# Construction of the B-row selector `pick_b` moved from the Pool engine to the Vector engine in the hand-scheduled Mamba block

A Trainium2 kernel in raw Bass, reviewed for correctness before it was run.

## The reference

~~~python
import numpy as np
import jax
import jax.numpy as jnp
def _softmax(x, axis=-1):
    return jax.nn.softmax(x, axis=axis)
def _gelu(x):
    return jax.nn.gelu(x, approximate=True)
def _silu(x):
    return jax.nn.silu(x)
def _sigmoid(x):
    return jax.nn.sigmoid(x)
def _layernorm(x, axis=-1, eps=1e-05):
    m = jnp.mean(x, axis=axis, keepdims=True)
    v = jnp.var(x, axis=axis, keepdims=True)
    return (x - m) / jnp.sqrt(v + eps)
def _scatter_add(tgt, idx, src, axis=0):
    return tgt.at[idx].add(src)
def _segment_sum(src, seg, n):
    return jax.ops.segment_sum(src, seg, n)
kernel_name = 'mk_cond_seq_d1_seqx_r4_dcbb06'
def setup_inputs(seed: int=0):
    np.random.seed(seed)
    _w = jnp.asarray
    def _rec_inputs():
        import jax
        import jax.numpy as jnp
        _rk = jax.random.key(seed)
        x = -0.0002928 + 1 * jax.random.normal(jax.random.fold_in(_rk, 1), (4, 512, 256), jnp.float32)
        _lenS = 512 - jax.random.randint(jax.random.fold_in(_rk, 7), (4,), 0, max(1, 512 // 4) + 1, jnp.int32)
        _lenS2 = 512 - jax.random.randint(jax.random.fold_in(_rk, 8), (4,), 0, max(1, 512 // 4) + 1, jnp.int32)
        cond_2048 = 0.0061147 + 1.02565 * jax.random.normal(jax.random.fold_in(_rk, 11), (4, 512), jnp.float32)
        return (x, cond_2048)
    x, cond_2048 = _rec_inputs()
    def _L0_cond_setup():
        import jax, jax.numpy as jnp
        import numpy as np
        D = 256
        DI = 512
        N = 16
        DT_RANK = 64
        D_CONV = 4
        EPS = 1e-05
        def _layernorm(x, g, b):
            mu = jnp.mean(x, axis=-1, keepdims=True)
            var = jnp.mean((x - mu) ** 2, axis=-1, keepdims=True)
            return (x - mu) * jax.lax.rsqrt(var + EPS) * g + b
        def _mamba(xn, in_proj_w, conv_w, conv_b, x_proj_w, dt_proj_w, dt_proj_b, A_log, D_param, out_proj_w):
            b, sl, _ = xn.shape
            xz = jnp.einsum('bsd,ed->bse', xn, in_proj_w)
            x_in, z = jnp.split(xz, 2, axis=-1)
            xt = jnp.transpose(x_in, (0, 2, 1))
            u = jax.lax.conv_general_dilated(xt, conv_w[:, None, :], (1,), [(D_CONV - 1, 0)], feature_group_count=DI, dimension_numbers=('NCH', 'OIH', 'NCH')) + conv_b[None, :, None]
            u = jax.nn.silu(jnp.transpose(u, (0, 2, 1)))
            x_dbl = jnp.einsum('bsd,ed->bse', u, x_proj_w)
            dt_r, B, C = jnp.split(x_dbl, [DT_RANK, DT_RANK + N], axis=-1)
            dt = jax.nn.softplus(jnp.einsum('bsr,dr->bsd', dt_r, dt_proj_w) + dt_proj_b)
            A = -jnp.exp(A_log)
            def step(h, inp):
                dt_t, B_t, C_t, u_t = inp
                dA = jnp.exp(dt_t[:, :, None] * A)
                h = h * dA + (dt_t * u_t)[:, :, None] * B_t[:, None, :]
                y = jnp.einsum('bdn,bn->bd', h, C_t)
                return (h, y)
            seq = (jnp.transpose(dt, (1, 0, 2)), jnp.transpose(B, (1, 0, 2)), jnp.transpose(C, (1, 0, 2)), jnp.transpose(u, (1, 0, 2)))
            h0 = jnp.zeros((b, DI, N), xn.dtype)
            _, ys = jax.lax.scan(step, h0, seq)
            y = jnp.transpose(ys, (1, 0, 2)) + u * D_param
            y = y * jax.nn.silu(z)
            return jnp.einsum('bsd,ed->bse', y, out_proj_w)
        key = jax.random.key(seed)
        ks = jax.random.split(key, 16)
        s = lambda fan: 1.0 / np.sqrt(fan)
        inp = {'x': jax.random.normal(ks[0], (2, 512, D), jnp.float32), 'c': jax.random.normal(ks[1], (2, 2 * D), jnp.float32), 'ln_g': jnp.ones((D,), jnp.float32), 'ln_b': jnp.zeros((D,), jnp.float32), 'ada_w': jax.random.normal(ks[2], (3 * D, 2 * D), jnp.float32) * s(2 * D), 'ada_b': jnp.zeros((3 * D,), jnp.float32), 'in_proj_w': jax.random.normal(ks[3], (2 * DI, D), jnp.float32) * s(D), 'conv_w': jax.random.normal(ks[4], (DI, D_CONV), jnp.float32) * s(D_CONV), 'conv_b': jnp.zeros((DI,), jnp.float32), 'x_proj_w': jax.random.normal(ks[5], (DT_RANK + 2 * N, DI), jnp.float32) * s(DI), 'dt_proj_w': jax.random.normal(ks[6], (DI, DT_RANK), jnp.float32) * s(DT_RANK), 'dt_proj_b': jax.random.uniform(ks[7], (DI,), jnp.float32, -4.0, -2.0), 'A_log': jnp.tile(jnp.log(jnp.arange(1, N + 1, dtype=jnp.float32)), (DI, 1)), 'D_param': jnp.ones((DI,), jnp.float32), 'out_proj_w': jax.random.normal(ks[8], (D, DI), jnp.float32) * s(DI)}
        return inp
    _L0_cond_all = _L0_cond_setup()
    _L0_cond_in = {k: v for k, v in _L0_cond_all.items() if k in ('ln_g', 'ln_b', 'ada_w', 'ada_b', 'in_proj_w', 'conv_w', 'conv_b', 'x_proj_w', 'dt_proj_w', 'dt_proj_b', 'A_log', 'D_param', 'out_proj_w')}
    del _L0_cond_all
    return {'x': x, 'cond_2048': cond_2048, 'L0_cond_ln_g': _L0_cond_in['ln_g'], 'L0_cond_ln_b': _L0_cond_in['ln_b'], 'L0_cond_ada_w': _L0_cond_in['ada_w'], 'L0_cond_ada_b': _L0_cond_in['ada_b'], 'L0_cond_in_proj_w': _L0_cond_in['in_proj_w'], 'L0_cond_conv_w': _L0_cond_in['conv_w'], 'L0_cond_conv_b': _L0_cond_in['conv_b'], 'L0_cond_x_proj_w': _L0_cond_in['x_proj_w'], 'L0_cond_dt_proj_w': _L0_cond_in['dt_proj_w'], 'L0_cond_dt_proj_b': _L0_cond_in['dt_proj_b'], 'L0_cond_A_log': _L0_cond_in['A_log'], 'L0_cond_D_param': _L0_cond_in['D_param'], 'L0_cond_out_proj_w': _L0_cond_in['out_proj_w']}
def reference(x, cond_2048, L0_cond_ln_g, L0_cond_ln_b, L0_cond_ada_w, L0_cond_ada_b, L0_cond_in_proj_w, L0_cond_conv_w, L0_cond_conv_b, L0_cond_x_proj_w, L0_cond_dt_proj_w, L0_cond_dt_proj_b, L0_cond_A_log, L0_cond_D_param, L0_cond_out_proj_w):
    import jax
    import jax.numpy as jnp
    def _L0_cond_ref(x, c, ln_g, ln_b, ada_w, ada_b, in_proj_w, conv_w, conv_b, x_proj_w, dt_proj_w, dt_proj_b, A_log, D_param, out_proj_w):
        import jax, jax.numpy as jnp
        import numpy as np
        D = 256
        DI = 512
        N = 16
        DT_RANK = 64
        D_CONV = 4
        EPS = 1e-05
        def _layernorm(x, g, b):
            mu = jnp.mean(x, axis=-1, keepdims=True)
            var = jnp.mean((x - mu) ** 2, axis=-1, keepdims=True)
            return (x - mu) * jax.lax.rsqrt(var + EPS) * g + b
        def _mamba(xn, in_proj_w, conv_w, conv_b, x_proj_w, dt_proj_w, dt_proj_b, A_log, D_param, out_proj_w):
            b, sl, _ = xn.shape
            xz = jnp.einsum('bsd,ed->bse', xn, in_proj_w)
            x_in, z = jnp.split(xz, 2, axis=-1)
            xt = jnp.transpose(x_in, (0, 2, 1))
            u = jax.lax.conv_general_dilated(xt, conv_w[:, None, :], (1,), [(D_CONV - 1, 0)], feature_group_count=DI, dimension_numbers=('NCH', 'OIH', 'NCH')) + conv_b[None, :, None]
            u = jax.nn.silu(jnp.transpose(u, (0, 2, 1)))
            x_dbl = jnp.einsum('bsd,ed->bse', u, x_proj_w)
            dt_r, B, C = jnp.split(x_dbl, [DT_RANK, DT_RANK + N], axis=-1)
            dt = jax.nn.softplus(jnp.einsum('bsr,dr->bsd', dt_r, dt_proj_w) + dt_proj_b)
            A = -jnp.exp(A_log)
            def step(h, inp):
                dt_t, B_t, C_t, u_t = inp
                dA = jnp.exp(dt_t[:, :, None] * A)
                h = h * dA + (dt_t * u_t)[:, :, None] * B_t[:, None, :]
                y = jnp.einsum('bdn,bn->bd', h, C_t)
                return (h, y)
            seq = (jnp.transpose(dt, (1, 0, 2)), jnp.transpose(B, (1, 0, 2)), jnp.transpose(C, (1, 0, 2)), jnp.transpose(u, (1, 0, 2)))
            h0 = jnp.zeros((b, DI, N), xn.dtype)
            _, ys = jax.lax.scan(step, h0, seq)
            y = jnp.transpose(ys, (1, 0, 2)) + u * D_param
            y = y * jax.nn.silu(z)
            return jnp.einsum('bsd,ed->bse', y, out_proj_w)
        ada = jnp.einsum('bc,ec->be', jax.nn.silu(c), ada_w) + ada_b
        shift, scale, gate = jnp.split(ada, 3, axis=1)
        xn = _layernorm(x, ln_g, ln_b)
        xn = xn * (1.0 + scale[:, None, :]) + shift[:, None, :]
        x_ssm = _mamba(xn, in_proj_w, conv_w, conv_b, x_proj_w, dt_proj_w, dt_proj_b, A_log, D_param, out_proj_w)
        return x + gate[:, None, :] * x_ssm
    x = _L0_cond_ref(x, cond_2048, L0_cond_ln_g, L0_cond_ln_b, L0_cond_ada_w, L0_cond_ada_b, L0_cond_in_proj_w, L0_cond_conv_w, L0_cond_conv_b, L0_cond_x_proj_w, L0_cond_dt_proj_w, L0_cond_dt_proj_b, L0_cond_A_log, L0_cond_D_param, L0_cond_out_proj_w)
    return x
_drawn_inputs = setup_inputs
def setup_inputs(seed=0):
    import zlib
    import numpy as np
    out = dict(_drawn_inputs(seed))
    spreads = {'L0_cond_ln_g': (1.0, 0.2),
     'L0_cond_ln_b': (0.0, 0.1),
     'L0_cond_ada_b': (0.0, 0.1),
     'L0_cond_conv_b': (0.0, 0.1),
     'L0_cond_D_param': (1.0, 0.2)}
    factors = {}
    for name, (base, spread) in spreads.items():
        noise = np.random.default_rng([zlib.crc32(name.encode()), seed]).standard_normal(out[name].shape)
        drawn = base * np.exp(spread * noise) if base else spread * noise
        out[name] = jnp.asarray(drawn.astype(out[name].dtype))
    for name, factor in factors.items():
        out[name] = (out[name] * factor).astype(out[name].dtype)
    return out
~~~

## The kernel before

This version failed with a data race:

~~~text
RaceCondition: Serialization hazard (Pool instruction with Q7 core 0 reading SBUF partitions 64-79 then Pool instruction with Q7 core 4 reading SBUF partitions 64-79): the earlier instruction is Pool instruction #10 and engine Pool is only synchronized with Pool instructions through #9 when the current instruction issues; two Q7 cores both reading, or both writing, the same 16 SBUF partitions at the same time can corrupt data and hang the Pool engine (seen on trn2 hardware). Make the Pool engine wait for the earlier instruction's completion before it issues the current one.
Earlier instruction:
I-293 :  PL TensorCopy wait:S[ident_ready]>=3 out=[dt.float32@pick_b_set+8192:[[128, 32], [1, 128]]] in=[dt.float32@ident_set+8256:[[128, 32], [0, 128]]]  update:S[pick_ready]++1
Current instruction:
I-295 :  PL TensorTensor wait:S[ln_step]>=3 out=[dt.float32@rstd_set:[[4, 128], [1, 4]]] in=[dt.float32@var_eps_set:[[4, 128], [1, 4]], dt.float32@minus_half_set:[[4, 128], [1, 4]]] op=AluOpType.pow  update:S[rstd_ready]++1
~~~

~~~python
import concourse.bass as bass
from concourse import mybir
from contextlib import ExitStack
def mamba_block(nc, x_rows, x_cols, c_cols, vectors, ada_w, in_x_w, in_z_w, x_proj_w, dt_proj_w, out_w, out_cols):
    F32 = mybir.dt.float32
    ALU = mybir.AluOpType
    ACT = mybir.ActivationFunctionType
    P = 128
    BATCHES, T, D = x_rows.shape
    DC = D // P
    KT = T // P
    DI = in_x_w.shape[2]
    C = DI // P
    E_DBL = x_proj_w.shape[2]
    R = dt_proj_w.shape[0] - 1
    N = (E_DBL - R) // 2
    TAPS = 4
    CC = c_cols.shape[1]
    EA = ada_w.shape[2] // P
    EPS = 1e-5
    U = N * C
    at = {}
    col = 0
    for name, width in (("ln_g", DC), ("ln_b", DC), ("ada_b", EA), ("conv_w", C * TAPS), ("conv_b", C),
                        ("d_param", C), ("a_log", C * N)):
        at[name] = col
        col += width
    VCOLS = col
    LAG = 5
    RA, RH, RP = 4, 4, LAG + 2
    RV, RC = 3, 5
    DVE_V = (7, 9, 12, 14)
    S = BATCHES * N
    ctx = ExitStack()
    with ctx:
        def sb(name, shape, dt=F32):
            return ctx.enter_context(nc.sbuf_tensor(name, shape, dt))
        def sem(name):
            return ctx.enter_context(nc.semaphore(name))
        vec = sb("vec", [P, VCOLS])
        w_x = sb("w_x", [P, DC, DI])
        w_z = sb("w_z", [P, DC, DI])
        w_xp = sb("w_xp", [P, C, E_DBL])
        w_dt = sb("w_dt", [R + 1, DI])
        w_out = sb("w_out", [P, C, D])
        ident = sb("ident", [P, P])
        v_buf = sb("v_buf", [P, RV, KT, DI])
        w_ada = v_buf[:].rearrange("p a k d -> p (a k d)")[:, 0:CC * EA * P].rearrange("p (c e) -> p c e", c=CC)
        cond = sb("cond", [P, CC, BATCHES])
        cond_s = sb("cond_s", [P, CC, BATCHES])
        ada = sb("ada", [P, EA, BATCHES])
        ln_scale = sb("ln_scale", [P, DC, BATCHES])
        ln_shift = sb("ln_shift", [P, DC, BATCHES])
        pick_b = sb("pick_b", [P, P])
        a_exp = sb("a_exp", [P, C * N])
        a_neg = sb("a_neg", [P, C * N])
        x_sb = sb("x_sb", [P, 2, KT, D])
        xt_sb = sb("xt_sb", [P, DC, T])
        stats = sb("stats", [P, KT, 6])
        mean_var = sb("mean_var", [P, KT, 2])
        var_eps = sb("var_eps", [P, KT])
        minus_half = sb("minus_half", [P, KT])
        rstd = sb("rstd", [P, KT])
        xh = sb("xh", [P, KT, D])
        xn = sb("xn", [P, 2, DC, T])
        u = sb("u", [P, C, T])
        dt_rank = sb("dt_rank", [R + 1, T])
        bc = sb("bc", [P, T])
        soft = sb("soft", [P, 2, T])
        dt = sb("dt", [P, 2, C, T])
        dtu = sb("dtu", [P, C, T])
        du = u
        dtu_rows = sb("dtu_rows", [P, 2, KT, DI])
        bc_rows = sb("bc_rows", [P, 2, KT, 2 * N])
        z_rows = sb("z_rows", [P, KT, DI])
        c_rep = sb("c_rep", [P, RC, T])
        d_a = sb("d_a", [P, RA, T])
        h = sb("h", [P, RH, T])
        prod = sb("prod", [P, RP, T])
        yg = sb("yg", [P, KT, DI])
        yg_cols = sb("yg_cols", [P, C, T])
        o_sb = sb("o_sb", [P, DC, T])
        c_dram = nc.dram_tensor("c_dram", [BATCHES, N, T], F32, kind="Internal").ap()
        y_ps = [ctx.enter_context(nc.psum_tensor(f"y_ps{k}", [P, DI], F32)) for k in range(KT)]
        dbu_ps = [ctx.enter_context(nc.psum_tensor(f"dbu_ps{i}", [P, T], F32)) for i in range(2)]
        work_ps = [ctx.enter_context(nc.psum_tensor(f"work_ps{i}", [P, T], F32)) for i in range(2)] + y_ps + dbu_ps
        loaded_c = sem("loaded_c")
        loaded_ada_w = [sem(f"loaded_ada_w{i}") for i in range(2)]
        loaded_w_x = sem("loaded_w_x")
        loaded_w_z = sem("loaded_w_z")
        loaded_w_xp = sem("loaded_w_xp")
        loaded_w_dt = sem("loaded_w_dt")
        loaded_w_out = sem("loaded_w_out")
        loaded_vec = sem("loaded_vec")
        loaded_x = [sem(f"loaded_x{i}") for i in range(2)]
        loaded_xt = sem("loaded_xt")
        c_stored = sem("c_stored")
        c_loaded = [sem(f"c_loaded{i}") for i in range(RC)]
        out_stored = sem("out_stored")
        pick_ready = sem("pick_ready")
        ident_zero = sem("ident_zero")
        ident_ready = sem("ident_ready")
        cond_ready = sem("cond_ready")
        ada_mm = sem("ada_mm")
        mod_step = sem("mod_step")
        mod_ready = sem("mod_ready")
        ada_read = sem("ada_read")
        a_exp_ready = sem("a_exp_ready")
        a_ready = sem("a_ready")
        KINDS = {"xt": DC, "in": C, "z": KT, "xp": 1, "dt": C, "bct": 1, "b_rep": 1, "du": KT, "yt": C, "o": DC}
        STEPS = {"in": DC, "z": DC, "xp": C, "o": C}
        made = {k: sem(f"{k}_made") for k in KINDS}
        taken = {k: sem(f"{k}_taken") for k in KINDS}
        dt_ready = taken["dt"]
        rank_ready = sem("rank_ready")
        ln_step = sem("ln_step")
        rstd_ready = sem("rstd_ready")
        xh_ready = sem("xh_ready")
        tap_ready = sem("tap_ready")
        conv_step = sem("conv_step")
        u_ready = sem("u_ready")
        sp_step = sem("sp_step")
        sp_ready = sem("sp_ready")
        dtu_ready = sem("dtu_ready")
        du_ready = sem("du_ready")
        v_act = sem("v_act")
        v_dve = sem("v_dve")
        da_ready = sem("da_ready")
        dbu_ready = sem("dbu_ready")
        dbu_first = sem("dbu_first")
        scan_done = sem("scan_done")
        prod_ready = sem("prod_ready")
        sum_done = sem("sum_done")
        gated = sem("gated")
        order = []
        def put(pos, engine, *what):
            order.append((pos, len(order), engine, what))
        bank_of = {}
        AA = 2
        def put_stage(pos, bank, kind, j, b, behind=(("act", AA),)):
            bank_of[kind, j, b] = work_ps[bank]
            for step in range(STEPS.get(kind, 1)):
                put(pos - (STEPS.get(kind, 1) - 1 - step) * 0.9, "pe", kind, j, b, step)
            for engine, lag in behind:
                put(pos + lag, engine, kind, j, b)
        def first_prologue():
            put(-99, "dve", "stats", 0, 0)
            put(-98, "pool", "rstd", 0, 0)
            put(-97, "dve", "xh", 0, 0)
            put(-96, "pe", "ada", 0, 2 * DC)
            put(-96, "dve", "mod")
            for i in range(DC):
                put_stage(-95 + 0.1 * i, i, "xt", i, 0, (("act", 0),))
            put(-94, "pe", "ada", 2 * DC, EA)
            put(-83, "dve", "ada_gate")
            for c in range(C):
                on_pe = -90 + 2 * c
                put_stage(on_pe, 2 + c, "in", c, 0, (("act", 1),))
                for delay in range(1, TAPS):
                    put(on_pe + 1, "dve", "tap", c, 0, delay)
                put(on_pe + 3.5, "act", "silu_u", c, 0)
            for k in range(2):
                put_stage(-83 + k, k, "z", k, 0, (("act", 2.6),))
            put(-79, "act", "exp_table", 0, 0)
            put(-78.9, "act", "a_exp")
            put(-78.1, "dve", "a_neg")
            put_stage(-79, 6, "xp", 0, 0, (("dve", 0), ("sp", 0)))
            put_stage(-77.4, 0, "bct", 0, 0, (("act", 2.9),))
            put_stage(-77.3, 1, "b_rep", 0, 0, ())
            for c in range(C):
                on_pe = -78 + (c if c else 0)
                put_stage(on_pe, 2 + c, "dt", c, 0, (("act", 0.4), ("dve", 1)))
                put(on_pe + 1, "dve", "dtu", c, 0)
                put(on_pe + 1, "dve", "first_dbu", c)
            for k in range(KT):
                put_stage(-73 + 0.1 * k, (0, 6, 7, 1)[k], "du", k, 0, (("act", 0),))
            for c in range(C):
                put(c + 0.5, "dve", "du", c, 0)
        def prologue(at, b):
            late = 6 if b == 1 else 0
            put(at - 8 + 1.5 * late, "dve", "stats", 0, b)
            put(at - 7.5 + 1.5 * late, "pool", "rstd", 0, b)
            put(at - 2 + late, "dve", "xh", 0, b)
            for i in range(DC):
                put_stage(at + i + late, i % 2, "xt", i, b)
            for c in range(C):
                on_pe = at + (8 + 3.2 * c if late else 4 + 3.5 * c)
                put_stage(on_pe, c % 2, "in", c, b)
                for delay in range(1, TAPS):
                    put(on_pe + AA + 0.5, "dve", "tap", c, b, delay)
            put(at + 22.4, "act", "silu_table", 0, b)
            for c in range(C):
                put(at + 22.6, "act", "silu_u", c, b)
            put(at + 22.8, "act", "exp_table", 0, b)
            put_stage(at + 25.7, 0, "xp", 0, b, (("act", AA), ("sp", 5)))
            put_stage(at + 29, 1, "bct", 0, b)
            for c in range(C):
                on_pe = at + 29.5 + 3 * c
                put_stage(on_pe, c % 2, "dt", c, b, (("act", AA), ("dve", AA + 1)))
                put(on_pe + AA + 2, "pool", "dtu", c, b)
                put(at + 54 + c, "dve", "du", c, b)
            for k in range(KT):
                put_stage(at + (49, 52, 52.8, 55.8)[k], k % 2, "du", k, b)
        def z_stage(at, b):
            for k in range(KT) if b else range(2, KT):
                put_stage(at + (18, 20.5, 22, 22.3)[k], k % 2, "z", k, b, ())
                put(at + (22.5 if k < 2 else 22.7), "act", "z", k, b)
            if b + 1 == BATCHES:
                put(at + 22.4, "act", "silu_table", 0, b)
                put(at + 22.8, "act", "exp_table", 0, b)
        def epilogue(at, b):
            for c in range(C):
                put_stage(at + (41.5, 44.5, 45, 48)[c], c % 2, "yt", c, b)
            for i in range(DC):
                put_stage(at + 58 + 5 * i, i % 2, "o", i, b, (("dve", 1), ("sp", 2)))
        units = [(s // N, s % N, c) for s in range(S - 2) for c in range(C)]
        units += [(s // N, s % N, c) for c in range(C) for s in (S - 2, S - 1)]
        place = {unit: i for i, unit in enumerate(units)}
        first_prologue()
        for b in range(BATCHES):
            if b + 1 < BATCHES:
                prologue(b * U, b + 1)
            z_stage(b * U, b)
            if b > 0:
                epilogue(b * U, b - 1)
        for s in range(S):
            put(-1 if s < RC else (s - RC + 1) * C + 0.5, "sp", "load_c", s // N, s % N)
        for i, (b, n, c) in enumerate(units):
            lag = LAG if i < len(units) - 2 * C else 3
            for engine in ("act", "pe", "dve", "pool"):
                put(i, engine, "unit", b, n, c)
            if n == 0:
                put(i + LAG, "pe", "start", b, c)
            put(i + lag, "pe", "sum", b, n, c)
            if n == N - 1:
                put(i + lag + 0.1, "dve", "gate", b, c)
                if b == BATCHES - 1:
                    put_stage(i + lag + 0.5, 2 + c, "yt", c, b, (("act", 0),))
                    for k in range(DC):
                        bank_of["o", k, b] = work_ps[k]
                        put(i + lag + 1, "pe", "o", k, b, c)
        for i in range(DC):
            put(S * C + 9, "dve", "o", i, BATCHES - 1)
            put(S * C + 9, "sp", "o", i, BATCHES - 1)
        for s in range(1, S):
            b, n = s // N, s % N
            for k in range(KT):
                put((s - (2 if s == S - 1 else 1)) * C + k + 0.01 if s > 1 else -72.9 + 0.1 * k, "dve" if n in DVE_V or s == 1 else "act", "v", b, n, k)
        order.sort(key=lambda o: o[:2])
        def work_of(engine):
            return [what for _, _, e, what in order if e == engine]
        before = {}
        last = [None] * len(work_ps)
        for what in work_of("pe"):
            if what[0] in KINDS and what[3] == 0:
                key = what[:3]
                bank = work_ps.index(bank_of[key])
                before[key], last[bank] = last[bank], key
        def nth(kind, j, b):
            return b * KINDS[kind] + j + 1
        def unit_no(b, n, c):
            return place[b, n, c]
        def v_engine(s):
            return "dve" if s % N in DVE_V or s == 1 else "act"
        v_ready = {"act": v_act, "dve": v_dve}
        def v_count(s, engine):
            return sum(v_engine(i) == engine for i in range(1, s + 1))
        def dbu_count(i):
            return i + 1 - C
        block = ctx.enter_context(nc.Block())
        @block.sync
        def _(sp):
            sp.dma_start(cond[:], c_cols).then_inc(loaded_c, 16)
            sp.dma_start(vec[:], vectors).then_inc(loaded_vec, 16)
            sp.dma_start(x_sb[:, 0], x_rows[0].rearrange("(k p) d -> p k d", p=P)).then_inc(loaded_x[0], 16)
            sp.dma_start(w_x[:], in_x_w).then_inc(loaded_w_x, 16)
            sp.dma_start(w_xp[:], x_proj_w).then_inc(loaded_w_xp, 16)
            sp.dma_start(w_dt[:], dt_proj_w).then_inc(loaded_w_dt, 16)
            sp.dma_start(x_sb[:, 1], x_rows[1].rearrange("(k p) d -> p k d", p=P)).then_inc(loaded_x[1], 16)
            sp.dma_start(w_z[:], in_z_w).then_inc(loaded_w_z, 16)
            sp.dma_start(w_out[:], out_w).then_inc(loaded_w_out, 16)
            sp.dma_start(xt_sb[:], x_cols[0].rearrange("(i p) t -> p i t", p=P)).then_inc(loaded_xt, 16)
            for what in work_of("sp"):
                if what[0] == "xp":
                    b = what[2]
                    sp.wait_ge(taken["xp"], b + 1)
                    sp.dma_start(c_dram[b], bc[R + N:R + 2 * N, :]).then_inc(c_stored, 16)
                    if b + 2 < BATCHES:
                        sp.wait_ge(xh_ready, b + 1)
                        sp.dma_start(x_sb[:, b % 2], x_rows[b + 2].rearrange("(k p) d -> p k d", p=P)).then_inc(loaded_x[b % 2], 16)
                elif what[0] == "load_c":
                    b, n = what[1:]
                    s = b * N + n
                    sp.wait_ge(c_stored, 16 * (b + 1))
                    if s >= RC:
                        sp.wait_ge(prod_ready, (s - RC + 1) * C)
                    sp.dma_start(c_rep[:, s % RC, :], c_dram[b, n:n + 1, :].broadcast_to([P, T])).then_inc(c_loaded[s % RC], 16)
                elif what[0] == "o":
                    k, b = what[1:]
                    sp.wait_ge(taken["o"], nth("o", k, b))
                    sp.dma_start(out_cols[b, k * P:(k + 1) * P, :], o_sb[:, k, :]).then_inc(out_stored, 16)
                    if k == DC - 1 and b + 1 < BATCHES:
                        sp.dma_start(xt_sb[:], x_cols[b + 1].rearrange("(i p) t -> p i t", p=P)).then_inc(loaded_xt, 16)
            sp.wait_ge(c_stored, 16 * BATCHES)
            sp.wait_ge(out_stored, 16 * DC * BATCHES)
        @block.gpsimd
        def _(pool):
            nc.gpsimd.memset(ident[:], 0.0).then_inc(ident_zero, 1)
            pool.wait_ge(ident_zero, 1)
            nc.gpsimd.affine_select(out=ident[:], in_=ident[:], compare_op=ALU.not_equal, fill=1.0, base=0,
                                    pattern=[[-1, P]], channel_multiplier=1).then_inc(ident_ready, 1)
            nc.gpsimd.memset(minus_half[:], -0.5).then_inc(ident_ready, 1)
            pool.wait_ge(ident_ready, 2)
            nc.gpsimd.memset(dt_rank[R:R + 1, :], 1.0).then_inc(ident_ready, 1)
            pool.wait_ge(ident_ready, 3)
            nc.gpsimd.tensor_copy(pick_b[R:E_DBL, :], ident[R:E_DBL, R:R + 1].broadcast_to([2 * N, P])).then_inc(pick_ready, 1)
            for what in work_of("pool"):
                if what[0] == "unit":
                    b, n, c = what[1:]
                    i = unit_no(b, n, c)
                    s = b * N + n
                    if c == 0:
                        pool.wait_ge(c_loaded[s % RC], 16 * (s // RC + 1))
                    pool.wait_ge(scan_done, i + 1)
                    if i >= RP:
                        pool.wait_ge(sum_done, i - RP + 1)
                    nc.gpsimd.tensor_tensor(prod[:, i % RP, :], h[:, i % RH, :], c_rep[:, s % RC, :], ALU.mult).then_inc(prod_ready, 1)
                elif what[0] == "rstd":
                    b = what[2]
                    pool.wait_ge(ln_step, 3 * b + 3)
                    nc.gpsimd.tensor_tensor(rstd[:], var_eps[:], minus_half[:], ALU.pow).then_inc(rstd_ready, 1)
                elif what[0] == "dtu":
                    c, b = what[1:]
                    pool.wait_ge(dt_ready, nth("dt", c, b))
                    if b > 0:
                        pool.wait_ge(made["du"], nth("du", KT - 1, b - 1))
                    nc.gpsimd.tensor_tensor(dtu[:, c, :], dt[:, b % 2, c, :], u[:, c, :], ALU.mult).then_inc(dtu_ready, 1)
        @block.tensor
        def _(pe):
            pe.wait_ge(ident_ready, 3)
            def ada_products(first, last):
                for m in range(first, last):
                    for k in range(CC):
                        op = nc.tensor.matmul(dbu_ps[1][:, m * BATCHES:(m + 1) * BATCHES], lhsT=w_ada[:, k, m * P:(m + 1) * P],
                                              rhs=cond_s[:, k, :], start=(k == 0), stop=(k == CC - 1))
                op.then_inc(ada_mm, 1)
            def stage(kind, j, b, step):
                ps = bank_of[kind, j, b]
                was = before[kind, j, b]
                first, final = step == 0, step == STEPS.get(kind, 1) - 1
                if first and was is not None:
                    if was[0] == "b_rep":
                        pe.wait_ge(dbu_first, C)
                    else:
                        pe.wait_ge(taken[was[0]], nth(*was))
                if kind == "xt":
                    pe.wait_ge(xh_ready, b + 1)
                    for k in range(KT):
                        last = nc.tensor.transpose(ps[:, k * P:(k + 1) * P], xh[:, k, j * P:(j + 1) * P], ident[:])
                elif kind == "in":
                    if first:
                        pe.wait_ge(loaded_w_x, 16)
                        pe.wait_ge(taken["xt"], nth("xt", DC - 1, b))
                    last = nc.tensor.matmul(ps[:], lhsT=w_x[:, step, j * P:(j + 1) * P], rhs=xn[:, b % 2, step, :],
                                            start=first, stop=final)
                elif kind == "z":
                    if first:
                        pe.wait_ge(loaded_w_z, 16)
                    last = nc.tensor.matmul(ps[:], lhsT=xn[:, b % 2, step, j * P:(j + 1) * P], rhs=w_z[:, step, :],
                                            start=first, stop=final)
                elif kind == "xp":
                    if first:
                        pe.wait_ge(loaded_w_xp, 16)
                    pe.wait_ge(u_ready, nth("in", step, b))
                    last = nc.tensor.matmul(ps[0:E_DBL, :], lhsT=w_xp[:, step, :], rhs=u[:, step, :], start=first, stop=final)
                elif kind == "dt":
                    pe.wait_ge(loaded_w_dt, 16)
                    pe.wait_ge(rank_ready, b + 1)
                    last = nc.tensor.matmul(ps[:], lhsT=w_dt[:, j * P:(j + 1) * P], rhs=dt_rank[:], start=True, stop=True)
                elif kind == "bct":
                    pe.wait_ge(taken["xp"], nth("xp", 0, b))
                    for k in range(KT):
                        last = nc.tensor.transpose(ps[:, k * 2 * N:(k + 1) * 2 * N], bc[R:E_DBL, k * P:(k + 1) * P],
                                                   ident[R:E_DBL, R:E_DBL])
                elif kind == "b_rep":
                    pe.wait_ge(pick_ready, 1)
                    last = nc.tensor.matmul(ps[:], lhsT=pick_b[R:E_DBL, :], rhs=bc[R:E_DBL, :], start=True, stop=True)
                elif kind == "du":
                    if b == 0 and ps is dbu_ps[1]:
                        pe.wait_ge(ada_read, 1)
                    pe.wait_ge(dtu_ready, nth("dt", C - 1, b))
                    for c in range(C):
                        last = nc.tensor.transpose(ps[:, c * P:(c + 1) * P], dtu[:, c, j * P:(j + 1) * P], ident[:])
                elif kind == "yt":
                    pe.wait_ge(gated, nth("yt", j, b))
                    for k in range(KT):
                        last = nc.tensor.transpose(ps[:, k * P:(k + 1) * P], yg[:, k, j * P:(j + 1) * P], ident[:])
                elif kind == "o":
                    if first:
                        pe.wait_ge(loaded_w_out, 16)
                    pe.wait_ge(taken["yt"], nth("yt", step, b))
                    last = nc.tensor.matmul(ps[:], lhsT=w_out[:, step, j * P:(j + 1) * P], rhs=yg_cols[:, step, :],
                                            start=first, stop=final)
                if final:
                    last.then_inc(made[kind], 1)
            for what in work_of("pe"):
                if what[0] in KINDS:
                    stage(*what)
                elif what[0] == "ada":
                    pe.wait_ge(loaded_ada_w[0 if what[1] == 0 else 1], 16)
                    pe.wait_ge(cond_ready, 1)
                    ada_products(*what[1:])
                elif what[0] == "unit":
                    b, n, c = what[1:]
                    i = unit_no(b, n, c)
                    if i < C:
                        continue
                    if c == 0:
                        s = b * N + n
                        pe.wait_ge(v_ready[v_engine(s)], v_count(s, v_engine(s)))
                    if i < C + 2:
                        pe.wait_ge(taken["du"], KT)
                    else:
                        pe.wait_ge(scan_done, i - 1)
                    for k in range(KT):
                        last = nc.tensor.transpose(dbu_ps[i % 2][:, k * P:(k + 1) * P], v_buf[:, (b * N + n) % RV, k, c * P:(c + 1) * P], ident[:])
                    last.then_inc(dbu_ready, 1)
                elif what[0] == "start":
                    b, c = what[1:]
                    pe.wait_ge(du_ready, nth("dt", c, b))
                    if b > 0:
                        pe.wait_ge(gated, C * (b - 1) + c + 1)
                    for k in range(KT):
                        nc.tensor.matmul(y_ps[c][:, k * P:(k + 1) * P], lhsT=du[:, c, k * P:(k + 1) * P], rhs=ident[:],
                                         is_transpose=True, start=(k == 0), stop=False, skip_group_check=True)
                elif what[0] == "sum":
                    b, n, c = what[1:]
                    i = unit_no(b, n, c)
                    pe.wait_ge(prod_ready, i + 1)
                    for k in range(KT):
                        last = nc.tensor.matmul(y_ps[c][:, k * P:(k + 1) * P], lhsT=prod[:, i % RP, k * P:(k + 1) * P],
                                                rhs=ident[:], is_transpose=True, start=False,
                                                stop=(n == N - 1 and k == KT - 1), skip_group_check=True)
                    last.then_inc(sum_done, 1)
        def scale_by_b(eng, done, b, n, k):
            scale = bc_rows[:, b % 2, k, n:n + 1]
            src, dst = dtu_rows[:, b % 2, k, :], v_buf[:, (b * N + n) % RV, k, :]
            if eng is nc.scalar:
                op = nc.scalar.activation(dst, src, ACT.Copy, scale=scale)
            else:
                op = nc.vector.tensor_scalar(dst, src, scale, None, ALU.mult)
            if k == KT - 1:
                op.then_inc(done, 1)
        def b_scaling(eng, on, b, n, k):
            s = b * N + n
            on.wait_ge(taken["du"], nth("du", k, b))
            if k == 0:
                on.wait_ge(taken["bct"], b + 1)
                if s > RV:
                    on.wait_ge(dbu_ready, dbu_count((s - RV + 1) * C - 1))
                elif s == RV:
                    on.wait_ge(scan_done, C)
                else:
                    on.wait_ge(ada_mm, 2)
            scale_by_b(eng, v_ready[v_engine(s)], b, n, k)
        @block.scalar
        def _(act):
            act.dma_start(w_ada[:, :, 0:2 * D], ada_w[:, :, 0:2 * D]).then_inc(loaded_ada_w[0], 16)
            act.dma_start(w_ada[:, :, 2 * D:], ada_w[:, :, 2 * D:]).then_inc(loaded_ada_w[1], 16)
            nc.scalar.preload_act_table_set("silu_and_others")
            act.wait_ge(loaded_c, 16)
            nc.scalar.activation(cond_s[:], cond[:], ACT.Silu).then_inc(cond_ready, 1)
            def stage(kind, j=0, b=0):
                if kind == "silu_u":
                    act.wait_ge(taken["in"], nth("in", j, b))
                    nc.scalar.activation(u[:, j, :], u[:, j, :], ACT.Silu).then_inc(u_ready, 1)
                    return
                if kind == "a_exp":
                    nc.scalar.activation(a_exp[:], vec[:, at["a_log"]:at["a_log"] + C * N], ACT.Exp).then_inc(a_exp_ready, 1)
                    return
                if kind in ("silu_table", "exp_table"):
                    nc.scalar.preload_act_table_set("silu_and_others" if kind == "silu_table" else "natural_log_exp_and_others")
                    return
                ps = bank_of[kind, j, b]
                act.wait_ge(made[kind], nth(kind, j, b))
                if kind == "xt":
                    if b == 0 and j == 0:
                        act.wait_ge(mod_ready, 1)
                    if b > 1:
                        act.wait_ge(made["z"], nth("z", KT - 1, b - 2))
                    nc.scalar.activation(xn[:, b % 2, j, :], ps[:], ACT.Identity, scale=ln_scale[:, j, b:b + 1],
                                         bias=ln_shift[:, j, b:b + 1]).then_inc(taken["xt"], 1)
                elif kind == "in":
                    if b > 0:
                        act.wait_ge(sum_done, unit_no(b - 1, 0, j) + 1)
                    w = at["conv_w"] + j * TAPS + TAPS - 1
                    nc.scalar.activation(u[:, j, :], ps[:], ACT.Identity, scale=vec[:, w:w + 1],
                                         bias=vec[:, at["conv_b"] + j:at["conv_b"] + j + 1]).then_inc(tap_ready, 1)
                elif kind == "z":
                    if b > 0:
                        act.wait_ge(gated, C * b)
                    nc.scalar.activation(z_rows[:, j, :], ps[:], ACT.Silu).then_inc(taken["z"], 1)
                elif kind == "xp":
                    if b > 0:
                        act.wait_ge(made["dt"], nth("dt", C - 1, b - 1))
                        act.wait_ge(made["bct"], nth("bct", 0, b - 1))
                        act.wait_ge(c_stored, 16 * b)
                    nc.scalar.copy(dt_rank[0:R, :], ps[0:R, :]).then_inc(rank_ready, 1)
                    nc.scalar.copy(bc[R:E_DBL, :], ps[R:E_DBL, :]).then_inc(taken["xp"], 1)
                elif kind == "dt":
                    i = b * C + j
                    if i >= 2:
                        act.wait_ge(dt_ready, i - 1)
                    nc.scalar.activation(soft[:, i % 2, :], ps[:], ACT.Abs).then_inc(sp_step, 1)
                    act.wait_ge(sp_step, 2 * i + 1)
                    nc.scalar.activation(soft[:, i % 2, :], soft[:, i % 2, :], ACT.Exp, scale=-1.0).then_inc(sp_step, 1)
                    act.wait_ge(sp_step, 2 * i + 2)
                    nc.scalar.activation(soft[:, i % 2, :], soft[:, i % 2, :], ACT.Ln, bias=1.0).then_inc(sp_ready, 1)
                elif kind == "bct":
                    if b >= 2:
                        for engine in ("act", "dve"):
                            act.wait_ge(v_ready[engine], v_count((b - 1) * N - 1, engine))
                    nc.scalar.copy(bc_rows[:, b % 2].rearrange("p k n -> p (k n)"), ps[:, 0:KT * 2 * N]).then_inc(taken["bct"], 1)
                elif kind == "du":
                    if b >= 2:
                        for engine in ("act", "dve"):
                            act.wait_ge(v_ready[engine], v_count((b - 1) * N - 1, engine))
                    nc.scalar.copy(dtu_rows[:, b % 2, j, :], ps[:]).then_inc(taken["du"], 1)
                elif kind == "yt":
                    if b > 0:
                        act.wait_ge(made["o"], nth("o", DC - 1, b - 1))
                    nc.scalar.copy(yg_cols[:, j, :], ps[:]).then_inc(taken["yt"], 1)
            for what in work_of("act"):
                if what[0] == "v":
                    b_scaling(nc.scalar, act, *what[1:])
                elif what[0] != "unit":
                    stage(*what)
                else:
                    b, n, c = what[1:]
                    i = unit_no(b, n, c)
                    if i == 0:
                        act.wait_ge(a_ready, 1)
                    if n == 0:
                        act.wait_ge(dt_ready, nth("dt", c, b))
                    if i >= RA:
                        act.wait_ge(scan_done, i - RA + 1)
                    nc.scalar.activation(d_a[:, i % RA, :], dt[:, b % 2, c, :], ACT.Exp,
                                         scale=a_neg[:, c * N + n:c * N + n + 1]).then_inc(da_ready, 1)
        @block.vector
        def _(dve):
            ada_ps = dbu_ps[1][:, 0:EA * BATCHES].rearrange("p (m b) -> p m b", m=EA)
            def spread(name, lo, width):
                return vec[:, at[name] + lo:at[name] + lo + width].unsqueeze(2).broadcast_to([P, width, BATCHES])
            def stage(kind, j=0, b=0, delay=0):
                if kind == "mod":
                    dve.wait_ge(loaded_vec, 16)
                    dve.wait_ge(ada_mm, 1)
                    nc.vector.tensor_tensor(ada[:, 0:2 * DC, :], ada_ps[:, 0:2 * DC, :], spread("ada_b", 0, 2 * DC),
                                            ALU.add).then_inc(mod_step, 1)
                    dve.wait_ge(mod_step, 1)
                    shift, scale = ada[:, 0:DC, :], ada[:, DC:2 * DC, :]
                    nc.vector.scalar_tensor_tensor(ln_scale[:], scale, 1.0, spread("ln_g", 0, DC), ALU.add, ALU.mult)
                    nc.vector.scalar_tensor_tensor(ln_shift[:], scale, 1.0, spread("ln_b", 0, DC), ALU.add,
                                                   ALU.mult).then_inc(mod_step, 1)
                    dve.wait_ge(mod_step, 2)
                    nc.vector.tensor_tensor(ln_shift[:], ln_shift[:], shift, ALU.add).then_inc(mod_ready, 1)
                elif kind == "ada_gate":
                    dve.wait_ge(ada_mm, 2)
                    nc.vector.tensor_tensor(ada[:, 2 * DC:, :], ada_ps[:, 2 * DC:, :], spread("ada_b", 2 * DC, DC),
                                            ALU.add).then_inc(ada_read, 1)
                elif kind == "a_neg":
                    dve.wait_ge(a_exp_ready, 1)
                    nc.vector.tensor_scalar(a_neg[:], a_exp[:], -1.0, None, ALU.mult).then_inc(a_ready, 1)
                elif kind == "xp":
                    ps = bank_of[kind, j, b]
                    dve.wait_ge(made["xp"], 1)
                    dve.wait_ge(ident_ready, 3)
                    nc.vector.tensor_copy(dt_rank[0:R, :], ps[0:R, :]).then_inc(rank_ready, 1)
                    nc.vector.tensor_copy(bc[R:E_DBL, :], ps[R:E_DBL, :]).then_inc(taken["xp"], 1)
                elif kind == "first_dbu":
                    dve.wait_ge(made["b_rep"], 1)
                    dve.wait_ge(dtu_ready, j + 1)
                    if j == 0:
                        dve.wait_ge(ada_mm, 2)
                    nc.vector.tensor_tensor(v_buf[:, 0, j, :], dtu[:, j, :], bank_of["b_rep", 0, 0][:],
                                            ALU.mult).then_inc(dbu_first, 1)
                elif kind == "stats":
                    dve.wait_ge(loaded_x[b % 2], 16 * (b // 2 + 1))
                    for k in range(KT):
                        last = nc.vector.bn_stats(stats[:, k, :], x_sb[:, b % 2, k, :])
                    last.then_inc(ln_step, 1)
                    dve.wait_ge(ln_step, 3 * b + 1)
                    for k in range(KT):
                        last = nc.vector.bn_aggr(mean_var[:, k, :], stats[:, k, :])
                    last.then_inc(ln_step, 1)
                    dve.wait_ge(ln_step, 3 * b + 2)
                    nc.vector.tensor_scalar(var_eps[:], mean_var[:, :, 1], EPS, None, ALU.add).then_inc(ln_step, 1)
                elif kind == "xh":
                    dve.wait_ge(rstd_ready, b + 1)
                    if b > 0:
                        dve.wait_ge(made["xt"], nth("xt", DC - 1, b - 1))
                    for k in range(KT):
                        last = nc.vector.tensor_scalar(xh[:, k, :], x_sb[:, b % 2, k, :], mean_var[:, k, 0:1],
                                                       rstd[:, k:k + 1], ALU.subtract, ALU.mult)
                    last.then_inc(xh_ready, 1)
                elif kind == "tap":
                    ps = bank_of["in", j, b]
                    if delay == 1:
                        dve.wait_ge(tap_ready, nth("in", j, b))
                    else:
                        dve.wait_ge(conv_step, (TAPS - 2) * (b * C + j) + delay - 1)
                    w = at["conv_w"] + j * TAPS + TAPS - 1 - delay
                    nc.vector.scalar_tensor_tensor(u[:, j, delay:T], ps[:, 0:T - delay], vec[:, w:w + 1], u[:, j, delay:T],
                                                   ALU.mult, ALU.add).then_inc(taken["in"] if delay == TAPS - 1 else conv_step, 1)
                elif kind == "dt":
                    i = b * C + j
                    ps = bank_of[kind, j, b]
                    dve.wait_ge(sp_ready, i + 1)
                    if b >= 2 and j == 0:
                        dve.wait_ge(da_ready, unit_no(b - 2, N - 1, C - 1) + 1)
                    nc.vector.scalar_tensor_tensor(dt[:, b % 2, j, :], ps[:], 0.0, soft[:, i % 2, :], ALU.max,
                                                   ALU.add).then_inc(dt_ready, 1)
                elif kind == "dtu":
                    dve.wait_ge(dt_ready, nth("dt", j, b))
                    nc.vector.tensor_tensor(dtu[:, j, :], dt[:, b % 2, j, :], u[:, j, :], ALU.mult).then_inc(dtu_ready, 1)
                elif kind == "du":
                    dve.wait_ge(dtu_ready, nth("dt", j, b))
                    nc.vector.tensor_scalar(du[:, j, :], u[:, j, :], vec[:, at["d_param"] + j:at["d_param"] + j + 1], None,
                                            ALU.mult).then_inc(du_ready, 1)
                elif kind == "o":
                    ps = bank_of[kind, j, b]
                    dve.wait_ge(made["o"], nth("o", j, b))
                    dve.wait_ge(loaded_xt, 16 * (b + 1))
                    if b > 0:
                        dve.wait_ge(out_stored, 16 * DC * b)
                    nc.vector.scalar_tensor_tensor(o_sb[:, j, :], ps[:], ada[:, 2 * DC + j, b:b + 1], xt_sb[:, j, :], ALU.mult,
                                                   ALU.add).then_inc(taken["o"], 1)
            for what in work_of("dve"):
                if what[0] == "v":
                    b_scaling(nc.vector, dve, *what[1:])
                elif what[0] == "unit":
                    b, n, c = what[1:]
                    i = unit_no(b, n, c)
                    if i < C:
                        dve.wait_ge(dbu_first, i + 1)
                    else:
                        dve.wait_ge(dbu_ready, dbu_count(i))
                    dve.wait_ge(da_ready, i + 1)
                    if i >= RH:
                        dve.wait_ge(prod_ready, i - RH + 1)
                    dbu = v_buf[:, 0, c, :] if i < C else dbu_ps[i % 2][:]
                    nc.vector.tensor_tensor_scan(h[:, i % RH, :], d_a[:, i % RA, :], dbu, 0.0, ALU.mult,
                                                 ALU.add).then_inc(scan_done, 1)
                elif what[0] == "gate":
                    b, c = what[1:]
                    dve.wait_ge(sum_done, unit_no(b, N - 1, c) + 1)
                    if b > 0:
                        dve.wait_ge(made["yt"], nth("yt", c, b - 1))
                    dve.wait_ge(taken["z"], nth("z", KT - 1, b))
                    own = slice(c * P, (c + 1) * P)
                    nc.vector.tensor_tensor(yg[:, :, own], y_ps[c][:].rearrange("p (k d) -> p k d", k=KT), z_rows[:, :, own],
                                            ALU.mult).then_inc(gated, 1)
                else:
                    stage(*what)
_INS = ["x_rows", "x_cols", "c_cols", "vectors", "ada_w", "in_x_w", "in_z_w", "x_proj_w", "dt_proj_w", "out_w"]
def kernel(**inputs):
    import numpy as np
    import concourse.bacc as bacc
    from concourse import mybir
    from concourse.bass_utils import run_bass_kernel_spmd
    w = {k.removeprefix("L0_cond_"): np.asarray(v) for k, v in inputs.items()}
    P = 128
    def chunks(a):
        return np.ascontiguousarray(np.moveaxis(a.reshape(a.shape[0] // P, P, *a.shape[1:]), 0, 1))
    x = w["x"]
    DI = w["in_proj_w"].shape[0] // 2
    names = ["ln_g", "ln_b", "ada_b", "conv_w", "conv_b", "D_param", "A_log"]
    laid = {
        "x_rows": x,
        "x_cols": x.transpose(0, 2, 1),
        "c_cols": chunks(w["cond_2048"].T),
        "vectors": np.concatenate([chunks(w[n]).reshape(P, -1) for n in names], axis=1),
        "ada_w": chunks(w["ada_w"].T),
        "in_x_w": chunks(w["in_proj_w"][:DI].T),
        "in_z_w": chunks(w["in_proj_w"][DI:].T),
        "x_proj_w": chunks(w["x_proj_w"].T),
        "dt_proj_w": np.concatenate([w["dt_proj_w"].T, w["dt_proj_b"][None, :]], axis=0),
        "out_w": chunks(w["out_proj_w"].T),
    }
    nc = bacc.Bacc("TRN2", target_bir_lowering=False, num_devices=1)
    arrays, args = {}, []
    for name in _INS:
        a = np.ascontiguousarray(laid[name])
        arrays[f"in_{name}"] = a
        args.append(nc.dram_tensor(f"in_{name}", a.shape, mybir.dt.from_np(a.dtype), kind="ExternalInput").ap())
    B, T, D = x.shape
    args.append(nc.dram_tensor("out_cols", (B, D, T), mybir.dt.float32, kind="ExternalOutput").ap())
    mamba_block(nc, *args)
    r = run_bass_kernel_spmd(nc, [arrays], core_ids=[0])
    return np.ascontiguousarray(r.results[0]["out_cols"].transpose(0, 2, 1))
~~~

## The change

`pick_b` broadcasts column R of the identity so that one matmul can replicate B row 0 over all partitions for the first four scans. Its copy starts at partition 64, and on Pool it collided with the next full-width Pool instruction. The change issues the copy on VectorE after `ident_ready` reaches 3. PE still waits on `pick_ready`, and Pool keeps only its setup and full-partition work.

~~~diff
--- before.py
+++ after.py
@@ -312,9 +312,8 @@
             nc.gpsimd.memset(minus_half[:], -0.5).then_inc(ident_ready, 1)
             pool.wait_ge(ident_ready, 2)
             nc.gpsimd.memset(dt_rank[R:R + 1, :], 1.0).then_inc(ident_ready, 1)
             pool.wait_ge(ident_ready, 3)
-            nc.gpsimd.tensor_copy(pick_b[R:E_DBL, :], ident[R:E_DBL, R:R + 1].broadcast_to([2 * N, P])).then_inc(pick_ready, 1)
             for what in work_of("pool"):
                 if what[0] == "unit":
                     b, n, c = what[1:]
                     i = unit_no(b, n, c)
@@ -634,8 +633,10 @@
                     if b > 0:
                         dve.wait_ge(out_stored, 16 * DC * b)
                     nc.vector.scalar_tensor_tensor(o_sb[:, j, :], ps[:], ada[:, 2 * DC + j, b:b + 1], xt_sb[:, j, :], ALU.mult,
                                                    ALU.add).then_inc(taken["o"], 1)
+            dve.wait_ge(ident_ready, 3)
+            nc.vector.tensor_copy(pick_b[R:E_DBL, :], ident[R:E_DBL, R:R + 1].broadcast_to([2 * N, P])).then_inc(pick_ready, 1)
             for what in work_of("dve"):
                 if what[0] == "v":
                     b_scaling(nc.vector, dve, *what[1:])
                 elif what[0] == "unit":
~~~

## The check

The check is the build for the chip, then a run in the instruction-level simulator with its race detector on. The run must end, and the outputs must be finite and agree with the reference within bounds. The ways it can end:

A. it passes
B. a data race: two accesses to the same memory (SBUF, PSUM or DRAM) that nothing orders, a PSUM bank conflict among them
C. a semaphore race: a wait that different increments can meet, or an increment or clear that is not ordered with a wait and can change what the wait sees
D. deadlock or hang: instructions wait on each other for ever, whether the build finds the cycle, the simulator stops, or the run times out
E. NaN or inf turns up in an output or on the way
F. wrong values: finite, but they differ from the reference by more than the check allows
G. a read of memory that was never written or still holds another tile's data, or an access out of bounds
H. the build refuses the kernel: no space, an operand or instruction that the hardware rules do not allow, or a check of the builder such as low-precision accumulation
I. the chip stops the program with an error

## The review, before the run

**The moved copy.** Pool raises `ident_ready` three times (affine_select, `minus_half`, `dt_rank`), and none of these depends on VectorE. So `dve.wait_ge(ident_ready, 3)` at the head of the vector block is always met. Source and destination both start at partition 64, and there is one SBUF input. The only reader is `b_rep`, behind `pe.wait_ge(pick_ready, 1)`. Safe.

**Pool.** The only partial-partition instruction left is the `dt_rank` memset, and `pool.wait_ge(ident_ready, 3)` follows it. Everything later covers 128 partitions. The reported hazard is gone.

**First prologue.**
- `pick_b[64+n, :]` is 1 only for n=0, so `b_rep` gives B row 0. Correct.
- `v_buf` slot 0 aliases `w_ada`; `first_dbu` waits `ada_mm >= 2`. Slot 0 is rewritten at s=3 behind `scan_done >= C`. Safe.
- Bank 1 passes from `b_rep` to `du` behind `dbu_first >= C`. Safe.
- `rank_ready`, `taken["xp"]` and `dtu_ready` change producer after batch 0, but each later increment is ordered through PE. Safe.

**Shared bank in the ada products.** `ada_products(4, 6)` writes `dbu_ps[1]` after the `xt` transposes. PE has then seen only `xh_ready`, while VectorE's `mod` reads columns 0:16 of that bank after `xh`. Nothing orders the two. The bytes are disjoint and the timing probably separates them, but a detector that orders accesses per bank would object here first. The Trainium skill's PSUM page says such engine pairs must be guarded by bank and quadrant.

**`prod` ring at the tail.** With lag 3 from unit 248 on, the sums run 246, 248, 247, 249, so `sum_done >= 248` does not prove that unit 247 was summed. Pool unit 254 also waits `scan_done >= 255`. That implies PE's transpose for unit 254, which PE issues after sum 247. Safe.

**Last batch's output stage: least trusted.** The final two states are interleaved, so unit (3, 15, 0) has index 249 and lag 3.
- `put(i + lag + 1, "pe", "o", k, b, c)` places step 0 of both `o(0,3)` and `o(1,3)` at 253.
- `epilogue(192, 2)` places `o(1,2)` by `at + 58 + 5 * i` at 255. Its four steps on bank 1 fall at 252.3, 253.2, 254.1 and 255.
- PE order on bank 1 is therefore `o(1,2)` step 0, then `o(1,3)` step 0, then `o(1,2)` steps 1 to 3.

The `before` map is built from step 0 entries, so `before["o",1,3]` is `("o",1,2)`. At 253 PE executes `pe.wait_ge(taken["o"], nth("o",1,2))`, which is `taken["o"] >= 6`. VectorE supplies the sixth increment only after `made["o"] >= 6`. PE raises that on step 3 of `o(1,2)`, at 255, behind the wait it is blocked in. PE waits on itself, and no other producer of `made["o"]` exists.

A second cycle runs through ACT:
- ACT's `yt(0,3)` at 252.5 waits `made["o"] >= 6`, and ACT units 253 and 254 sit behind it.
- VectorE's gate for c=1 sits behind scans 253 and 254, which need those ACT units.
- PE's `yt(1,3)` at 254.5 needs that gate and precedes the last step of `o(1,2)`.

Without the tail interleave and shorter lag, `o(1,3)` would start at 258, after 255. The previous run stopped at the first `rstd`, so it never reached this code.

**Other checks.** SBUF totals about 195 KB per partition and PSUM uses eight banks; both are unchanged in kind from a version that built. The softplus, scan and fp32 transpose accumulation show no numeric concern. No unwritten read was found.

Chances: A 4%, B 23%, C 1%, D 67%, E 1%, F 1%, G 1%, H 1%, I 1%.

Forecast: D

## The result

The version failed with a data race.

~~~text
PsumBankConflict: PSUM bank conflict (core 0): PE WRITE(dbu_ps1) and the earlier DVE READ(dbu_ps1) both use PSUM bank 5, partitions 0-31, and nothing orders them: the earlier instruction is DVE instruction #15 and engine PE is only synchronized with DVE instructions through #14. Two engines may not access one 2048-byte PSUM bank within the same 32-partition quadrant at the same time, reads included and whether or not their bytes overlap (here partitions 0-127 on DVE and 0-127 on PE): the bank is one single-ported RAM per partition and the hardware does not arbitrate. On trn2 the NEFF runs to completion and NRT reports TRAINIUM_NC_ERROR_TYPE_PSUM_COLLISION (NRT_EXEC_COMPLETED_WITH_ERR, code 1004), a colliding read can return corrupted data and a colliding Activation or DVE write is mostly dropped; measured for every pairing of a PE write, an Activation read or write and a DVE read or write in one block, clean across quadrants and across banks. Order the two with a semaphore wait, or put them on different banks. (neuron-cc's scheduler fences such pairs, in a pass concourse does not run; Tile serializes the accesses to each PSUM bank.)
Prior Instruction I-5874 : DVE TensorTensor wait:S[ada_mm]>=1 out=[dt.float32@ada_set:[[24, 128], [1, 16]]] in=[dt.float32@dbu_ps1_set:[[512, 128], [1, 16]], dt.float32@vec_set+4:[[98, 128], [1, 4], [0, 4]]] op=AluOpType.add  update:S[mod_step]++1
Current Instruction I-1195 :  PE Matmult wait:S[cond_ready]>=1 out=[dt.float32@dbu_ps1_set+16:[[512, 128], [1, 4]]] in=[dt.float32@cond_s_set:[[16, 128], [1, 4]], dt.float32@v_buf_set+512:[[6144, 128], [1, 128]]] start_tensor_calc=True stop_tensor_calc=False tile_size=(128, 128) tile_position=(0, 0) 
~~~

## The repair

A later version passed the same check. Against the failing version:

~~~diff
--- before.py
+++ after.py
@@ -164,7 +164,7 @@
             put(-79, "act", "exp_table", 0, 0)
             put(-78.9, "act", "a_exp")
             put(-78.1, "dve", "a_neg")
-            put_stage(-79, 6, "xp", 0, 0, (("dve", 0), ("sp", 0)))
+            put_stage(-79, 7, "xp", 0, 0, (("dve", 0), ("sp", 0)))
             put_stage(-77.4, 0, "bct", 0, 0, (("act", 2.9),))
             put_stage(-77.3, 1, "b_rep", 0, 0, ())
             for c in range(C):
@@ -209,10 +209,11 @@
                 put(at + 22.4, "act", "silu_table", 0, b)
                 put(at + 22.8, "act", "exp_table", 0, b)
         def epilogue(at, b):
+            early = 37.5 if b + 2 == BATCHES else 0
             for c in range(C):
-                put_stage(at + (41.5, 44.5, 45, 48)[c], c % 2, "yt", c, b)
+                put_stage(at + (41.5, 44.5, 45, 48)[c] - early, c % 2, "yt", c, b)
             for i in range(DC):
-                put_stage(at + 58 + 5 * i, i % 2, "o", i, b, (("dve", 1), ("sp", 2)))
+                put_stage(at + 58.7 + 3.3 * i - 1.19 * early, i % 2, "o", i, b, (("dve", 1), ("sp", 2)))
         units = [(s // N, s % N, c) for s in range(S - 2) for c in range(C)]
         units += [(s // N, s % N, c) for c in range(C) for s in (S - 2, S - 1)]
         place = {unit: i for i, unit in enumerate(units)}
@@ -340,7 +341,7 @@
             def ada_products(first, last):
                 for m in range(first, last):
                     for k in range(CC):
-                        op = nc.tensor.matmul(dbu_ps[1][:, m * BATCHES:(m + 1) * BATCHES], lhsT=w_ada[:, k, m * P:(m + 1) * P],
+                        op = nc.tensor.matmul(dbu_ps[1 if m < 2 * DC else 0][:, m * BATCHES:(m + 1) * BATCHES], lhsT=w_ada[:, k, m * P:(m + 1) * P],
                                               rhs=cond_s[:, k, :], start=(k == 0), stop=(k == CC - 1))
                 op.then_inc(ada_mm, 1)
             def stage(kind, j, b, step):
@@ -385,7 +386,7 @@
                     pe.wait_ge(pick_ready, 1)
                     last = nc.tensor.matmul(ps[:], lhsT=pick_b[R:E_DBL, :], rhs=bc[R:E_DBL, :], start=True, stop=True)
                 elif kind == "du":
-                    if b == 0 and ps is dbu_ps[1]:
+                    if b == 0 and ps is dbu_ps[0]:
                         pe.wait_ge(ada_read, 1)
                     pe.wait_ge(dtu_ready, nth("dt", C - 1, b))
                     for c in range(C):
@@ -547,14 +548,14 @@
                                          scale=a_neg[:, c * N + n:c * N + n + 1]).then_inc(da_ready, 1)
         @block.vector
         def _(dve):
-            ada_ps = dbu_ps[1][:, 0:EA * BATCHES].rearrange("p (m b) -> p m b", m=EA)
+            mod_ps, gate_ps = (ps[:, 0:EA * BATCHES].rearrange("p (m b) -> p m b", m=EA) for ps in (dbu_ps[1], dbu_ps[0]))
             def spread(name, lo, width):
                 return vec[:, at[name] + lo:at[name] + lo + width].unsqueeze(2).broadcast_to([P, width, BATCHES])
             def stage(kind, j=0, b=0, delay=0):
                 if kind == "mod":
                     dve.wait_ge(loaded_vec, 16)
                     dve.wait_ge(ada_mm, 1)
-                    nc.vector.tensor_tensor(ada[:, 0:2 * DC, :], ada_ps[:, 0:2 * DC, :], spread("ada_b", 0, 2 * DC),
+                    nc.vector.tensor_tensor(ada[:, 0:2 * DC, :], mod_ps[:, 0:2 * DC, :], spread("ada_b", 0, 2 * DC),
                                             ALU.add).then_inc(mod_step, 1)
                     dve.wait_ge(mod_step, 1)
                     shift, scale = ada[:, 0:DC, :], ada[:, DC:2 * DC, :]
@@ -565,7 +566,7 @@
                     nc.vector.tensor_tensor(ln_shift[:], ln_shift[:], shift, ALU.add).then_inc(mod_ready, 1)
                 elif kind == "ada_gate":
                     dve.wait_ge(ada_mm, 2)
-                    nc.vector.tensor_tensor(ada[:, 2 * DC:, :], ada_ps[:, 2 * DC:, :], spread("ada_b", 2 * DC, DC),
+                    nc.vector.tensor_tensor(ada[:, 2 * DC:, :], gate_ps[:, 2 * DC:, :], spread("ada_b", 2 * DC, DC),
                                             ALU.add).then_inc(ada_read, 1)
                 elif kind == "a_neg":
                     dve.wait_ge(a_exp_ready, 1)
~~~

## Which parts matter

Each of these was run through the same check:

- the repair without its part at lines 388 to 388 (from `if b == 0 and ps is dbu_ps[1]:`) of the failing version: passed the check
- only the part of the repair at lines 343 to 343 (from `op = nc.tensor.matmul(dbu_ps[1][:, m * BATCHES:(m + 1) * BATCHES], lhs`) of the failing version: read memory that it had not written, or went out of bounds ("RuntimeError: Attempt to read data for psum tensor dbu_ps1 (id: 6) accessed memory that's uninitialized")
- the repair without its part at lines 167 to 167 (from `put_stage(-79, 6, "xp", 0, 0, (("dve", 0), ("sp", 0)))`) of the failing version: failed with a data race ("PsumBankConflict: PSUM bank conflict (core 0): DVE READ(dbu_ps0) and the earlier PE WRITE(dbu_ps0) both use PSUM bank 4, partitions 0-31, and nothing orders them: the earlier instruction is PE instruction #46 and engine DVE is only synchronized with PE instructions through #38. Two engines may not access one 2048-byte PSUM bank within the same 32-partition quadrant at the same time, reads included and whether or not their bytes overlap (here partitions 0-95 on PE and 0-127 on DVE): the bank is one single-ported RAM per partition and the hardware does not")
- the repair without its part at lines 212 to 215 (from `for c in range(C):`) of the failing version: deadlocked ("DeadlockException: Deadlock detected! / simulate(): machine quiescent with 12 timeline(s) still parked — deadlock: /   core 0 I-1154: parked on SemWait { wait: SyncWait { sync_type: semaphore, id: 165, ant_name: Some("scan_done"), wait_mode: sem_ge_imm, wait_value: Some(254), wait_reg: None }, receive_overhead_ns: 8 }")
- only the part of the repair at lines 167 to 167 (from `put_stage(-79, 6, "xp", 0, 0, (("dve", 0), ("sp", 0)))`) of the failing version: failed with a data race, as before
- only the part of the repair at lines 212 to 215 (from `for c in range(C):`) of the failing version: failed with a data race, as before

## Why

**The fault.** The modulation products are made in two parts, and both land in `dbu_ps[1]`. `ada_products` writes `dbu_ps[1][:, m * BATCHES:(m + 1) * BATCHES]`, with m 0 to 3 in the first part and 4 and 5 in the second. VectorE's `mod` reads columns 0:16 of the same bank after `ada_mm >= 1`. The bytes are disjoint but the bank is the same.

PE's order in `first_prologue` is ada part one (-96), the two `xt` stages (-95, -94.9), then ada part two (-94). The `xt` stages wait only for `xh_ready` on the VectorE side, because banks 0 and 1 have no earlier user. Part two waits for `loaded_ada_w[1]` and `cond_ready`. None of these follows `mod`. PE first waits on something behind `mod` in the `in` stage, through `taken["xt"]`, since ACT's `xt` waits `mod_ready`. That is after part two.

The message's numbers fit. VectorE issues `pick_b` (1), four `bn_stats` (5), four `bn_aggr` (9), `var_eps` (10), four `xh` operations (14), then `mod`'s first add (15). PE knows of #14 through `xh_ready` and not of #15. The matmul named writes element 16 and reads `w_ada` at 512, which is m=4, k=0.

The `pick_b` move did not create this. The ada and `mod` lines are unchanged, and the earlier run stopped on the Pool hazard. That hazard is not what stopped this run.

**What removes it.** The new line 343 sends m >= 4 to `dbu_ps[0]`, and `gate_ps` (lines 550 and 568) reads it there; `mod_ps` keeps `dbu_ps[1]`. PE then writes one bank while VectorE reads another. This is a cure, not a silencing.

- Line 343 alone gives an uninitialized read of `dbu_ps1`: `ada_gate` still looks in the old bank, so the reader must move with the writer.
- Line 167 moves `xp` off `dbu_ps0`. Without it, `ada_gate` and `xp` meet there. The first three `xp` steps wait only for `u_ready` 1 to 3, whose taps precede `ada_gate` on VectorE. Line 167 alone leaves the original race.
- Line 388 is not needed for the check: the repair passes without it. `du` already waits `dtu_ready` 4, and VectorE issues those `dtu` operations after `ada_gate`.

**A second, separate fault.** Lines 212 to 215 have nothing to do with the race; alone they leave it. Without them the repaired program deadlocks. PE's order near the end is `o(1,2)` step 0 (252.3), `yt(0,3)` (252.5), `o(0,3)` step 0 (253), `o(1,3)` step 0 (253), then unit 253, and `o(1,2)` step 3 (255).

`o(0,3)` step 0 waits for `taken["yt"] >= 13`. ACT's `yt(0,3)` gives that only after `made["o"] >= 6`. PE raises the sixth at `o(1,2)` step 3, behind its own wait. Unit 253's transposes never issue, so `scan_done` stays at 253. The printed waiter wants 254, which fits Pool's unit 253; the message does not name the engine. The repair starts batch 2's epilogue much earlier.

**Not settled.** Lines 343, 550, 557 and 568 together without the rest were not run. Keeping one bank and making PE wait for `mod_step >= 1` before part two would also order this pair by the code; not run.

## On a chip

Yes, if the two overlap in time: the Trainium skill's PSUM page says a TensorE write against a VectorE read of one bank and quadrant raises `PSUM_COLLISION`, disjoint columns included, and that colliding reads mostly return wrong data. Here that could corrupt the layer-norm scale and shift. Nothing shown tells whether the accesses would actually overlap on hardware.

## The review in hindsight

The review named the cause exactly: `ada_products(4, 6)` against `mod`, with PE having seen only `xh_ready`. It then chose another letter.

The step that went wrong is "The bytes are disjoint and the timing probably separates them". Timing was assumed, and it does not matter to a check that asks for an ordering. The same sentence goes on to say a per-bank detector "would object here first", yet B received 23%. The check's list of endings names a PSUM bank conflict among data races. The schedule positions also settle which fault comes first: -94 for the ada products, 253 for the tail. A deadlock that the simulator meets only at the end does not hide an unordered pair in the first prologue.

The deadlock it found is real, as the run without lines 212 to 215 shows, so that tracing was sound in substance. One detail is off: PE parks one entry earlier, at `o(0,3)` step 0 on `taken["yt"]`. The loop closes through ACT's `yt(0,3)` wait, which the review listed in its second cycle, but at this entry and not at `yt(1,3)`; the `taken["o"] >= 6` wait is not reached.

## What to carry to other kernels

When one PSUM bank is filled in several parts, check that the writer of each later part waits for the reader of the earlier one, or that the reader waits for the last part; disjoint columns do not help, because the PSUM page's rule goes by bank and quadrant. Moving a part to another bank means moving its reader and rechecking every other user of that bank, as the run without the `xp` move shows. After a fix clears the first report, trace the rest of the program: two further faults lay behind the Pool hazard here. Rank several faults by which comes first in the run.
